# A change to a kernel

A Trainium2 kernel in raw Bass. Each change is traced through the code before it is run; then its result is given, and at the end why.

## The inputs

From the reference program:

~~~python
kernel_name = 'mk_lm_tower_d2_tok_ids768_r4_0ce7c9'
~~~

The reference program's inputs, by name, type and shape:

~~~text
x: int32 [4, 1024]
L0_tok_weight: float32 [192, 50257]
L0_attn_W_qkv: float32 [12, 16, 48]
L0_attn_b_qkv: float32 [12, 48]
L0_attn_W_out: float32 [192, 192]
L0_attn_b_out: float32 [192]
L0_ffn_router_w: float32 [192, 8]
L0_ffn_router_b: float32 [8]
L0_ffn_w1: float32 [8, 192, 512]
L0_ffn_w2: float32 [8, 192, 512]
L0_ffn_w3: float32 [8, 512, 192]
L1_attn_w_qkv: float32 [576, 192]
L1_attn_b_qkv: float32 [576]
L1_attn_w_proj: float32 [192, 192]
L1_attn_b_proj: float32 [192]
L1_attn_projection: float32 [64, 16]
L1_ffn_w_router: float32 [8, 192]
L1_ffn_expert_bias: float32 [8]
L1_ffn_Wg: float32 [8, 384, 192]
L1_ffn_Wu: float32 [8, 384, 192]
L1_ffn_Wd: float32 [8, 192, 384]
L1_ffn_sg: float32 [384, 192]
L1_ffn_su: float32 [384, 192]
L1_ffn_sd: float32 [192, 384]
~~~

## The kernel

This version passes the check below. Parts that the changes do not touch are left out, as marked.

~~~python
from contextlib import ExitStack, contextmanager
import numpy as np
import concourse.bass as bass
from concourse import mybir
F32 = mybir.dt.float32
BF16 = mybir.dt.bfloat16
I32 = mybir.dt.int32
U32 = mybir.dt.uint32
ALU = mybir.AluOpType
ACT = mybir.ActivationFunctionType
AX = mybir.AxisListType
P = 128
D = 192
DB = D - P
B, S = 4, 1024
T = B * S
NT = T // P
CT = 4
CHUNK = CT * P
TB = S // P
H, HD = 12, 16
GH = 4
NG = H // GH
GD = GH * HD
# ... lines 25 to 27 left out
PARTS = 3
Q_STACK = (0, 0, 1, 1, 0, 2)
K_STACK = (0, 1, 0, 1, 2, 0)
MAIN = DB // HD
LEAST = -3.0e38
MAX_ROW = (len(Q_STACK) - MAIN) * HD
# ... lines 34 to 36 left out
START = 1
CHUNKS = NT // CT
# ... lines 39 to 41 left out
class Semaphores:
# ... lines 43 to 55 left out
    def make_ready(self, eng):
        for sem in self.waiting:
            eng.sem_inc(sem, START)
# ... lines 59 to 61 left out
def numbered(names, n):
    return [f"{name}{i}" for name in names.split() for i in range(n)]
class Chain:
    def __init__(self, eng, sem, per_turn=0, turn=0):
        self.eng, self.sem, self.base, self.n, self.per_turn = eng, sem, turn * per_turn, 0, per_turn
    def __call__(self, ins):
        self.n += 1
        ins.then_inc(self.sem, 1)
        self.eng.wait_ge(self.sem, START + self.base + self.n)
def sems(new_sem, names):
    return {n: new_sem(n) for n in names.split()}
def layer_norm_stats(nc, dve, link, tiles, stats, mv, var_eps, var_ready):
    dve.nop(nofuse=True)
    for j, tile in enumerate(tiles):
# ... lines 76 to 82 left out
def layer_norm_apply(nc, link, tiles, normed, mv, var_eps, std, tmp):
    link(nc.vector.reciprocal(tmp, std))
    link(nc.vector.tensor_tensor(tmp, tmp, var_eps, ALU.mult))
    link(nc.vector.tensor_tensor(tmp, tmp, std, ALU.add))
    link(nc.vector.tensor_scalar(tmp, tmp, 0.5, None, ALU.mult))
    link(nc.vector.reciprocal(tmp, tmp))
    for j, tile in enumerate(tiles):
        last = nc.vector.tensor_scalar(normed[:, j, :], tile, mv[:, j, 0:1], tmp[:, j:j + 1],
                                       ALU.subtract, ALU.mult)
# ... lines 92 to 102 left out
def main_rows_of(odd):
    return slice(odd * DB, (odd + 1) * DB)
def rest_rows_of(odd):
    return slice(odd * DB, odd * DB + MAX_ROW + 1)
def load_stack(eng, s, b, g, which, odd):
    main, rest, order = ((s.q_main, s.q_rest, Q_STACK), (s.k_main, s.k_rest, K_STACK))[which]
    for k, part in enumerate(order):
        stack, row = (main, odd * DB + k * HD) if k < MAIN else (rest, odd * DB + (k - MAIN) * HD)
        src = s.qk_parts[which, part, bass.ds(b * D + g * GD, GD), :].rearrange("(s u r) t -> u r s t", u=2, r=HD)
        eng.dma_start(stack[row:row + HD, g, :, :], src[odd]).then_inc(s.loaded[g], 16)
STACK_LOADS = 4 * len(Q_STACK)
def load_stacks(eng, s, b, g):
# ... lines 115 to 120 stand in the diff
        def sb(name, shape, dt=F32):
            return ctx.enter_context(nc.sbuf_tensor("ep_" + name, shape, dt))
        h, v_nat, ps = s.h, s.v_nat, s.psum
        ids = sb("ids", [P, NT], I32)
        w_a = sb("w_a", [P, 2, P])
        w_b = sb("w_b", [DB, P])
        wv_a = sb("wv_a", [P, D])
        wv_b = sb("wv_b", [DB + 1, D])
        bias = sb("bias", [P, 3])
        first_root = sb("first_root", [P, 1])
        stats = sb("stats", [P, 2, CT, 6])
        mv = sb("mv", [P, 2, CT, 2])
        var_eps = sb("var_eps", [P, 2, CT])
        std = sb("std", [P, 2, CT])
        tmp = sb("tmp", [P, 2, CT])
        xn = sb("xn", [P, 2, CT, D])
        xt_a = sb("xt_a", [P, 2, CHUNK])
        xt_b = sb("xt_b", [DB + 1, 2, CHUNK])
        rest = sb("rest", [P, 2, 3, CHUNK])
# ... lines 140 to 147 stand in the diff
        @block.gpsimd
        def _(pool):
            nc.gpsimd.memset(s.ident[:], 0.0).then_inc(m["ep_pool_link"], 1)
            pool.wait_ge(m["ep_pool_link"], START + 1)
            nc.gpsimd.affine_select(out=s.ident[:], in_=s.ident[:], compare_op=ALU.not_equal, fill=1.0, base=0,
                                    pattern=[[-1, P]], channel_multiplier=1).then_inc(m["ep_ident"], 1)
            pool.wait_ge(m["ep_ids"], START + 16)
            GATHERED_AHEAD = 3
            for chunk in range(-GATHERED_AHEAD, NT // CT):
                for t in range((chunk + GATHERED_AHEAD) * CT, min((chunk + GATHERED_AHEAD + 1) * CT, NT)):
                    if t >= TB:
                        pool.wait_ge(gathered[t % TB], 16 * (t // TB))
# ... lines 160 to 166 stand in the diff
                                            ALU.subtract).then_inc(two["low"][u], 1)
        @block.sync
        def _(sp):
            sp.dma_start(ids[:], a["ids"]).then_inc(m["ep_ids"], 16)
            for dst, src in ((w_a[:], a["w0_qk_a"]), (w_b[:], a["w0_qk_b"]), (wv_a[:], a["w0_v"][0:P, :]),
                             (wv_b[:], a["w0_v"][P:D + 1, :]), (bias[:], a["b0_qk"])):
# ... lines 173 to 187 stand in the diff
                            sp.wait_ge(two["sent"][w], START + 64)
                    if 0 <= early < 4:
                        load_stack(sp, s, 0, 0, early // 2, early % 2)
        @block.vector
        def _(dve):
            nc.vector.memset(xt_b[DB:DB + 1, :, :], 1.0).then_inc(m["ep_ones"], 1)
            def norm(c):
                k, u = divmod(c, 2)
# ... lines 196 to 199 left out
                layer_norm_stats(nc, dve, link, tiles, stats[:, u], mv[:, u], var_eps[:, u], two["var"][u])
                return link, tiles
            def normalise(c, link, tiles):
                k, u = divmod(c, 2)
                dve.wait_ge(two["std"][u], START + k + 1)
                dve.wait_ge(two["xt_ps"][u], START + k)
                layer_norm_apply(nc, link, tiles, xn[:, u], mv[:, u], var_eps[:, u], std[:, u],
                                 tmp[:, u]).then_inc(two["xn"][u], 1)
# ... lines 208 to 226 stand in the diff
            nc.scalar.activation(first_root[:], s.ident[:, 0:1], ACT.Sqrt)
            act.wait_ge(m["ep_weights"], START + 80)
            act.wait_ge(m["ep_ones"], START + 1)
            def root(c):
                k, u = divmod(c, 2)
                act.wait_ge(two["var"][u], START + k + 1)
                nc.scalar.activation(std[:, u], var_eps[:, u], ACT.Sqrt).then_inc(two["std"][u], 1)
            def copy_xt(c):
                k, u = divmod(c, 2)
                act.wait_ge(two["xt_ps"][u], START + k + 1)
                act.wait_ge(two["v_ps"][u], START + 2 * k)
                nc.scalar.copy(xt_a[:, u, :], ps[:, PS_XA, :]).then_inc(two["xt"][u], 1)
                nc.scalar.copy(xt_b[0:DB, u, :], ps[0:DB, PS_XB, :]).then_inc(two["xt"][u], 1)
            def high(c, r):
                k, u = divmod(c, 2)
                act.wait_ge(m["ep_qk_ps"], START + 3 * c + r + 1)
                act.wait_ge(two["sent"][u], START + 64 * k)
                nc.scalar.activation(parts[:, u, r, 0, :], ps[:, PS_QK + r, :], ACT.Identity,
                                     bias=bias[:, r:r + 1]).then_inc(two["high"][u], 1)
            def middle(c, r):
                act.wait_ge(m["ep_rest"], START + 3 * c + r + 1)
                nc.scalar.copy(parts[:, c % 2, r, 1, :], rest[:, c % 2, r, :]).then_inc(two["middle"][c % 2], 1)
            def copy_v(c, half):
                k, u = divmod(c, 2)
                act.wait_ge(two["v_ps"][u], START + 2 * k + half + 1)
# ... lines 252 to 258 left out
            for c in range(CHUNKS):
                for r in range(3):
                    high(c, r)
                    if r == 0 and c + 2 < CHUNKS:
                        root(c + 2)
                middle(c, 0)
                if c + 1 < CHUNKS:
                    copy_xt(c + 1)
                middle(c, 1)
                copy_v(c, 0)
                middle(c, 2)
                copy_v(c, 1)
        @block.tensor
        def _(pe):
# ... lines 273 to 275 left out
            def transpose(c):
                k, u = divmod(c, 2)
                pe.wait_ge(two["xn"][u], START + k + 1)
                if c:
                    k0, u0 = divmod(c - 1, 2)
                    pe.wait_ge(two["xt"][u0], START + 2 * (k0 + 1))
                for j in range(CT):
                    nc.tensor.transpose(ps[:, PS_XA, j * P:(j + 1) * P], xn[:, u, j, 0:P], s.ident[:])
                    last = nc.tensor.transpose(ps[0:DB, PS_XB, j * P:(j + 1) * P], xn[:, u, j, P:D], s.ident[:])
                last.then_inc(two["xt_ps"][u], 1)
            transpose(0)
            for c in range(CHUNKS):
                k, u = divmod(c, 2)
                pe.wait_ge(two["xt"][u], START + 2 * (k + 1))
# ... lines 290 to 299 left out
                for half in range(2):
                    pe.wait_ge(m["ep_v_left"], START + 2 * c)
                    for j in range(2):
                        toks = slice((2 * half + j) * P, (2 * half + j + 1) * P)
# ... lines 304 to 306 left out
                    last.then_inc(two["v_ps"][u], 1)
def softmax_attention(nc, a, s):
    with ExitStack() as ctx:
# ... lines 310 to 320 left out
        v_ext = sb("v_ext", [P, NG, TB, GH, W])
        probs = sb("probs", [P, 2, GH, HALF])
        out_t = sb("out_t", [P, 2, HALF])
        half_max = sb("half_max", [P, NG, GH, TB, 2])
        row_max = sb("row_max", [P, NG, GH, TB])
        max_rows = sb("max_rows", [GH * TB, NG, P], BF16)
# ... lines 327 to 331 left out
        max_dram = nc.dram_tensor("max_rows_dram", [NG, GH * TB, P], BF16, kind="Internal").ap()
        def per_group(name):
            return [new_sem(f"sa_{name}{g}") for g in range(NG)]
# ... lines 335 to 345 left out
        GROUPS = B * NG
# ... lines 347 to 355 left out
        before = pairs_of(0, 0, PAIRS) + pairs_of(1, 0, 2) + ["rows"] + pairs_of(1, 2, AHEAD)
# ... lines 357 to 376 left out
        place = {u: i for i, u in enumerate(order)}
# ... lines 378 to 380 left out
            r, k = turn(place[unit])
            return ring_free[r], START + k + 1
        def load_max(sp, g, b):
            sp.dma_start(max_dram[g], max_rows[:, g, :]).then_inc(max_stored[g], 16)
            sp.wait_ge(max_stored[g], START + 16 * (b + 1))
            rows = max_dram[g].rearrange("(o s u k) t -> u o s (k t)", o=1, u=2, k=TB)
            for odd in range(2):
                row = odd * DB + MAX_ROW
# ... lines 389 to 396 stand in the diff
            sp.wait_ge(rows_taken, START + 1)
            load_max(sp, 0, 0)
            for n in range(GROUPS - 1):
                b, g = divmod(n, NG)
                sp.wait_ge(*taken(("rows", n + 1)))
                load_max(sp, (n + 1) % NG, (n + 1) // NG)
                if b + 1 < B:
                    sp.wait_ge(scores_done[g], START + 2 * STEPS * (b + 1))
                    for u in range(2):
                        sp.wait_ge(s.parts_sent[u], START + 4 * 16 * (b + 2))
                    load_stacks(sp, s, b + 1, g)
        @block.gpsimd
        def _(pool):
# ... lines 410 to 414 left out
            for odd in range(2):
                row = odd * DB + MAX_ROW
                nc.gpsimd.memset(k_rest[row:row + 1, :, :, :], 1.0).then_inc(ones_row, 1)
# ... lines 418 to 433 left out
            def extend_v(n):
                b, g = divmod(n, NG)
                pool.wait_ge(pv_done[g], START + STEPS * b)
                src = v_nat[:, b * TB:(b + 1) * TB, g * GD:(g + 1) * GD]
                nc.gpsimd.tensor_copy(v_ext[:, g, :, :, 0:HD], src.rearrange("p t (s d) -> p t s d", s=GH)
                                      ).then_inc(v_ready[g], 1)
            def divide(n, half):
                b, g = divmod(n, NG)
# ... lines 442 to 447 left out
            for n in range(NG):
                extend_v(n)
            router_constants()
            for n in range(GROUPS):
                for half in range(2):
                    divide(n, half)
                if n + NG < GROUPS:
                    extend_v(n + NG)
            pool.wait_ge(out_done, START + 2 * GROUPS)
        @block.vector
        def _(dve):
            def maximum(unit, r, k):
                n, hd, qt, half = unit[1:]
                dve.wait_ge(ring_full[r], START + k + 1)
                nc.vector.tensor_reduce(half_max[:, n % NG, hd, qt, half:half + 1], ps[:, 4 + r, :], AX.X,
                                        ALU.max).then_inc(ring_free[r], 1)
            def combine(n, written):
                for sem, count in written:
                    dve.wait_ge(sem, count)
                g = n % NG
# ... lines 468 to 487 left out
            newest = {n: max(i for i, u in enumerate(order) if u[:2] == ("max", n)) for n in range(1, GROUPS)}
            combine_at = {min(newest[n] + SLOTS, place[("rows", n)]): n for n in newest}
            invert_at = {place[u] + 2 * PER: u[1:] for u in order if u[0] == "out"}
            for i, unit in enumerate(order):
# ... lines 492 to 503 left out
        def _(act):
            def exps(n, st):
                b, g = divmod(n, NG)
                for pair in range(2):
                    act.wait_ge(scores_done[g], START + 2 * STEPS * b + 2 * st + pair + 1)
                    if pair == 0 and (n > 0 or st >= 2):
                        pn, pst = (n, st - 2) if st >= 2 else (n - 1, STEPS + st - 2)
                        act.wait_ge(pv_done[pn % NG], START + STEPS * (pn // NG) + pst + 1)
                    nc.scalar.activation(probs[:, st % 2, 2 * pair:2 * pair + 2, :], ps[:, 2 * pair:2 * pair + 2, :],
                                         ACT.Exp, scale=SCALE0).then_inc(exp_done[g], 1)
            def copy_out(n, half):
                act.wait_ge(pv_done[n % NG], START + STEPS * (n // NG) + TB * (half + 1))
# ... lines 516 to 521 left out
            def take_rows(n, r, k):
                act.wait_ge(ring_full[r], START + k + 1)
                if n >= NG:
                    act.wait_ge(max_stored[n % NG], START + 16 * (n // NG))
                nc.scalar.activation(max_rows[:, n % NG, :], ps[0:GH * TB, 4 + r, 0:P], ACT.Identity, scale=-1.0
# ... lines 527 to 552 left out
            for i, (n, st) in enumerate(steps):
# ... lines 554 to 563 left out
        def _(pe):
            def scores(n, st, pair):
                b, g = divmod(n, NG)
# ... lines 567 to 570 left out
                if (n, st) != (0, 0):
                    pn, pst = (n, st - 1) if st else (n - 1, STEPS - 1)
                    pe.wait_ge(exp_done[pn % NG], START + 2 * STEPS * (pn // NG) + 2 * pst + pair + 1)
                keys, queries = slice(kt * P, (kt + 1) * P), slice(half * HALF, (half + 1) * HALF)
# ... lines 575 to 583 left out
            def produce(unit, r, k):
                kind, n = unit[0], unit[1]
                b, g = divmod(n, NG)
# ... lines 587 to 607 left out
            def times_v(n, st):
                b, g = divmod(n, NG)
# ... lines 610 to 619 left out
            def differences_of(i, n, p, qt):
# ... lines 621 to 629 left out
                bank, queries = 4 * (i % 2), slice(qt * P, (qt + 1) * P)
# ... lines 631 to 657 left out
            for i, (n, st) in enumerate(steps):
# ... lines 659 to 667 left out
def close_attention(nc, a, s):
    with ExitStack() as ctx:
# ... lines 670 to 675 left out
        rows_ta = sb("rows_ta", [P, 2, CHUNK])
        rows_tb = sb("rows_tb", [DB + 1, 2, CHUNK])
        x2_t = sb("x2_t", [P, 2, 2, CHUNK])
# ... lines 679 to 681 left out
        std = sb("std", [P, 2, CT])
        tmp = sb("tmp", [P, 2, CT])
        weights = s.out_weights
# ... lines 685 to 687 left out
        rows_act, var, std_done, x2_act, x2_dve, added = (new_sem("ca_" + n) for n in (
            "rows_act", "var", "std", "x2_act", "x2_dve", "added"))
        block = ctx.enter_context(nc.Block(no_gpsimd_drain=True))
        PS_A, PS_B, PS_O, PS_XA, PS_XB, PS_L = 0, 1, 2, 4, 5, 6
        def tiles_of(c, first=0, n=CT):
            return slice(c * CT + first, c * CT + first + n)
        def x2_cols(u, w, rows_of=slice(0, P), j=0, n=CHUNK):
            return x2_t[rows_of, u, w, j:j + n]
        @block.sync
        def _(sp):
            for dst, src in s.expert_weights:
                sp.dma_start(dst, src).then_inc(s.experts_loaded, 16)
# ... lines 700 to 708 left out
        def _(dve):
# ... lines 710 to 712 left out
            def copy_x2(c):
# ... lines 714 to 716 left out
                rows_of = slice(0, DB)
# ... lines 718 to 723 left out
            for c in range(CHUNKS):
# ... lines 725 to 734 left out
                layer_norm_stats(nc, dve, link, tiles, stats[:, u], mv[:, u], var_eps[:, u], var)
                dve.wait_ge(std_done, START + c + 1)
                layer_norm_apply(nc, link, tiles, attn[:, tiles_of(c), :], mv[:, u], var_eps[:, u], std[:, u],
# ... lines 738 to 743 left out
        def _(act):
# ... lines 745 to 757 left out
            for c in range(CHUNKS):
# ... lines 759 to 762 left out
                act.wait_ge(var, START + c + 1)
                nc.scalar.activation(std[:, c % 2], var_eps[:, c % 2], ACT.Sqrt).then_inc(std_done, 1)
            copy_x2(CHUNKS - 1)
        @block.tensor
        def _(pe):
            pe.wait_ge(weights, START + 64)
            pe.wait_ge(ones, START + 2)
            def transposes(src, bank_a, bank_b):
                for j in range(CT):
                    nc.tensor.transpose(ps[:, bank_a, j * P:(j + 1) * P], src[:, j, 0:P], s.ident[:])
                    last = nc.tensor.transpose(ps[0:DB, bank_b, j * P:(j + 1) * P], src[:, j, P:D], s.ident[:])
# ... lines 774 to 784 left out
            def project_out(c):
# ... lines 786 to 789 left out
                for half in range(2):
                    for j in range(2):
                        toks = slice((2 * half + j) * P, (2 * half + j + 1) * P)
# ... lines 793 to 796 left out
            def compute_logits(c):
# ... lines 798 to 802 left out
                for j in range(CT):
                    dst = ps[:, PS_L, j * E:(j + 1) * E]
                    rows_of = slice(0, RB)
                    nc.tensor.matmul(dst, x2_cols(u, 0, slice(0, P), j * P, P), wr_a[:], start=True, stop=False)
# ... lines 807 to 820 left out
class SharedExpert:
    PARTS = F1 // P
    LOADS = 6
    def __init__(self, a, sb, new_sem, work):
        self.xt = sb("xt", [P, 2, T])
# ... lines 826 to 829 left out
        self.silu, self.up, self.g = (work[:, i * 2 * CHUNK:(i + 1) * 2 * CHUNK].rearrange("p (u c) -> p u c", u=2)
                                      for i in range(3))
        self.y = work[:, 6 * CHUNK:6 * CHUNK + CT * D]
# ... lines 833 to 847 left out
def shared_up(nc, pe, s, n):
    sh, ps = s.shared, s.psum
    chunk, f = divmod(n, sh.PARTS)
    gate, up = (ps[:, bank, :] for bank in sh.banks(n)[:2])
    x = [sh.xt[:, w, chunk * CHUNK:(chunk + 1) * CHUNK] for w in range(2)]
    cols = slice(f * P, (f + 1) * P)
    LOW, HIGH = slice(0, DB), slice(DB, P)
    pe.wait_ge(*sh.multiplied(n))
    nc.tensor.matmul(gate, sh.up_a[:, 0, cols], x[0], start=True, stop=False)
    nc.tensor.matmul(up, sh.up_a[:, 1, cols], x[1], start=True, stop=False)
    nc.tensor.matmul(gate, sh.up_b[HIGH, cols], x[1][HIGH], start=False, stop=True).then_inc(sh.gate_ps, 1)
    nc.tensor.matmul(up, sh.up_b[LOW, cols], x[0][LOW], start=False, stop=True).then_inc(sh.up_ps, 1)
def shared_down(nc, pe, s, n):
    sh, ps = s.shared, s.psum
    chunk, f = divmod(n, sh.PARTS)
    y = sh.banks(n)[2]
    if f == 0:
        pe.wait_ge(sh.y_copied, START + 2 * chunk)
# ... lines 866 to 883 left out
def shared_add(nc, dve, s, chunk):
    sh, ps = s.shared, s.psum
    y = sh.banks(chunk * sh.PARTS)[2]
    dve.wait_ge(sh.down_done, START + sh.PARTS * (chunk + 1))
    for half in range(2):
        tiles = s.h[:, chunk * CT + 2 * half:chunk * CT + 2 * half + 2, :]
# ... lines 890 to 894 left out
def route(nc, a, s, layer, k_top):
    with ExitStack() as ctx:
# ... lines 897 to 952 left out
        def _(sp):
            if layer == 1:
                sp.dma_start(bias[:], a["b1_expert"]).then_inc(m["bias"], 16)
                for dst, src in s.expert_weights:
                    sp.dma_start(dst, src).then_inc(s.experts_loaded, 16)
            s.semaphores.make_ready(sp)
        @block.gpsimd
        def _(pool):
# ... lines 961 to 968 left out
            def add_y(chunk):
                sh = s.shared
                pool.wait_ge(sh.y_copied, START + 2 * (chunk + 1))
# ... lines 972 to 1012 left out
        def _(act):
# ... lines 1014 to 1020 left out
            def copy_y(chunk):
                sh = s.shared
                act.wait_ge(sh.down_done, START + sh.PARTS * (chunk + 1))
                act.wait_ge(sh.y_added, START + chunk - CHUNK0)
# ... lines 1025 to 1048 left out
        def _(dve):
# ... lines 1050 to 1054 left out
            nc.vector.tensor_tensor(shifted[:], s.logits[:], over(top[:].unsqueeze(2), te),
                                    ALU.subtract).then_inc(m["shifted"], 1)
# ... lines 1057 to 1110 left out
            if layer == 0:
                for u in range(2):
                    dve.wait_ge(s.x_saved[u], START + 16 * B)
# ... lines 1114 to 1147 left out
def experts(nc, a, s, layer, k_top, x_tokens, y_rows, out):
    with ExitStack() as ctx:
# ... lines 1150 to 1161 left out
        xt = sb("xt", [P, 2, 2, P])
# ... lines 1163 to 1185 left out
        def _(pool):
# ... lines 1187 to 1209 left out
            for u in range(2):
                pool.wait_ge(s.x_saved[u], START + 16 * B)
# ... lines 1212 to 1226 left out
        def _(sp):
# ... lines 1228 to 1239 left out
            if layer == 0:
                for dst, src in s.relu_loads(a):
                    sp.dma_start(dst, src).then_inc(s.relu_weights, 16)
                for dst, src in s.out_loads(a, 1):
                    sp.dma_start(dst, src).then_inc(s.out_weights, 16)
# ... lines 1245 to 1256 left out
        def _(act):
            def copy_x(k):
                act.wait_ge(x_ps, START + k + 1)
                act.wait_ge(up_ps, START + 2 * k)
                nc.scalar.copy(xt[:].rearrange("p u v c -> p (u v c)"), ps[:, PS_X, :]).then_inc(xt_done, 1)
# ... lines 1262 to 1289 left out
        def _(dve):
# ... lines 1291 to 1296 left out
            def take_y(k, u):
# ... lines 1298 to 1300 left out
                nc.vector.tensor_copy(to_rows[:, u:u + 1], s.slot_rows[:, bass.ds(2 * k + u, 1)]).then_inc(y_done, 1)
# ... lines 1302 to 1353 left out
            for n in behind:
                shared_product(nc, dve, s, n)
                chunk, f = divmod(n, SharedExpert.PARTS)
# ... lines 1357 to 1367 left out
        def _(pe):
# ... lines 1369 to 1388 left out
            def half_rows(k):
                pe.wait_ge(xt_done, START + k + 1)
                pe.wait_ge(w_b_done, START + 2 * (k + 1))
                for u in range(2):
                    if not isinstance(k, int) or k > 0:
                        pe.wait_ge(g_done, START + 2 * (k - 1) + u + 1)
                    for c in range(FC):
                        cols = slice(c * P, (c + 1) * P)
# ... lines 1397 to 1451 left out
def relu_attention_and_close(nc, a, s, y_rows):
    with ExitStack() as ctx:
# ... lines 1454 to 1475 left out
        std = sb("std", [P, 2, CT])
        tmp = sb("tmp", [P, 2, CT])
        xn = sb("xn", [P, 2, CT, D])
        xt = sb("xt", [P, 2, 2, CHUNK])
# ... lines 1480 to 1504 left out
        weights, out_weights = s.relu_weights, s.out_weights
        (halved, zeroed, chain, mixing, mixed, mixed_first, var, ln_std, normed, xt_full, xt_done, accumulated, ctx_copied,
         context_ready) = (new_sem("ra_" + n) for n in (
             "halved", "zeroed", "chain", "mixing", "mixed", "mixed_first", "var", "std", "normed", "xt_full", "xt",
# ... lines 1509 to 1527 left out
        closing = [("ct", B - 1, 0)]
# ... lines 1529 to 1533 left out
        for n, unit in enumerate(order + closing):
# ... lines 1535 to 1544 left out
        def _(sp):
            def load_rows(c):
# ... lines 1547 to 1550 left out
                sp.dma_start(rows[:, c % 2], y_rows[c * CHUNK:(c + 1) * CHUNK, :].rearrange("(t p) d -> p t d", p=P)
# ... lines 1552 to 1555 left out
            for dst, src in sh.loads:
                sp.dma_start(dst, src).then_inc(sh.loaded, 16)
# ... lines 1558 to 1563 left out
        def _(pool):
            def close_experts(c):
                u = c % 2
                pool.wait_ge(landed[u], START + 16 * (c // 2 + 1))
                chunk = slice(c * CT, (c + 1) * CT)
                nc.gpsimd.tensor_copy(rounded[:], rows[:, u]).then_inc(mixing, 1)
                pool.wait_ge(mixing, START + 2 * (c - 2) + 1)
                nc.gpsimd.tensor_tensor(rows[:, u], rounded[:], s.gate[:, 0, chunk].unsqueeze(2).to_broadcast([P, CT, D]),
                                        ALU.mult).then_inc(mixing, 1)
                pool.wait_ge(mixing, START + 2 * (c - 2) + 2)
                nc.gpsimd.tensor_tensor(h[:, chunk, :], h[:, chunk, :], rows[:, u], ALU.add).then_inc(mixed, 1)
# ... lines 1575 to 1580 left out
        def _(dve):
# ... lines 1582 to 1585 left out
            def close_experts(c):
                dve.wait_ge(landed[c % 2], START + 16)
                chunk = slice(c * CT, (c + 1) * CT)
                link(nc.vector.tensor_copy(rounded_first[:], rows[:, c % 2]))
                link(nc.vector.tensor_tensor(rows[:, c % 2], rounded_first[:], s.gate[:, 0, chunk].unsqueeze(2).to_broadcast(
                    [P, CT, D]), ALU.mult))
                nc.vector.tensor_tensor(h[:, chunk, :], h[:, chunk, :], rows[:, c % 2], ALU.add).then_inc(mixed_first, 1)
            def tiles_of(c):
                return [h[:, c * CT + j, :] for j in range(CT)]
            def statistics(c):
# ... lines 1596 to 1601 left out
                layer_norm_stats(nc, dve, link, tiles_of(c), stats[:, u], mv[:, u], var_eps[:, u], var)
            def normalise(c):
# ... lines 1604 to 1607 left out
                layer_norm_apply(nc, link, tiles_of(c), xn[:, u], mv[:, u], var_eps[:, u], std[:, u],
# ... lines 1609 to 1632 left out
            def read_context(b):
# ... lines 1634 to 1637 left out
                halves = [(lo, slice(lo * M_FEAT, (lo + 1) * M_FEAT), slice(lo * HD, (lo + 1) * HD)) for lo in range(HEADS)]
                for lo, part, cols in halves:
                    last = nc.vector.tensor_copy(k_sums[part], got[part, 1, :, cols])
                link(last)
                for lo, part, cols in halves:
# ... lines 1643 to 1645 left out
                for lo, part, cols in halves:
                    for p in range(PH):
                        at = (HEADS * p + lo) * V1
                        nc.vector.tensor_copy(context[part, :, p, at + HD:at + V1], k_sums[part, p::PH, 0:1])
                        last = nc.vector.tensor_tensor(context[part, :, p, at:at + HD], got[part, 0, p::PH, cols],
# ... lines 1651 to 1692 left out
            read_context(B - 1)
# ... lines 1694 to 1711 left out
        def _(act):
            nc.scalar.activation(first_root[:], s.ident[:, 0:1], ACT.Sqrt)
            def root(c):
                u = c % 2
                act.wait_ge(var, START + c + 1)
                nc.scalar.activation(std[:, u], var_eps[:, u], ACT.Sqrt).then_inc(ln_std, 1)
            def copy_xt(c, w):
                act.wait_ge(xt_full, START + 2 * c + w + 1)
                nc.scalar.copy(xt[:, c % 2, w, :], ps[:, PS_X, :]).then_inc(xt_done, 1)
# ... lines 1721 to 1735 left out
            def copy_rows(c):
                if c >= 2:
                    act.wait_ge(*full(("po", c - 2, 1)))
                for i, dst in enumerate((rows_ta[:, c % 2, :], rows_tb[0:DB, c % 2, :])):
# ... lines 1740 to 1742 left out
            def copy_x2(c):
                for w in range(2):
                    unit = ("x2", c, w)
                    act.wait_ge(*full(unit))
                    nc.scalar.copy(sh.xt[:, w, c * CHUNK:(c + 1) * CHUNK], ps[:, bank(unit), :]
# ... lines 1748 to 1803 left out
        def _(pe):
# ... lines 1805 to 1808 left out
            def transpose(c, w):
                pe.wait_ge(normed, START + c + 1)
                pe.wait_ge(xt_done, START + 2 * c + w)
                for j in range(CT):
                    last = nc.tensor.transpose(ps[:, PS_X, j * P:(j + 1) * P], xn[:, c % 2, j, w * DB:w * DB + P],
                                               s.ident[:])
                last.then_inc(xt_full, 1)
            def project_qk(c):
# ... lines 1817 to 1820 left out
                x = [xt[:, c % 2, w, :] for w in range(2)]
                nc.tensor.matmul(dst[0], w_full[:, 0, :], x[0], start=True, stop=False)
                nc.tensor.matmul(dst[1], w_full[:, 1, :], x[1], start=True, stop=False)
                nc.tensor.matmul(dst[0], w_half[HIGH, 0, :], xt[HIGH, c % 2, 1, :], start=False, stop=True
                                 ).then_inc(ring_full[bank(units[0])], 1)
                nc.tensor.matmul(dst[1], w_half[LOW, 1, :], xt[LOW, c % 2, 0, :], start=False, stop=True
                                 ).then_inc(ring_full[bank(units[1])], 1)
                nc.tensor.matmul(dst[2], w_half[HIGH, 2, :], xt[HIGH, c % 2, 1, :], start=True, stop=False)
                nc.tensor.matmul(dst[2], w_full[:, 2, :], x[0], start=False, stop=True
                                 ).then_inc(ring_full[bank(units[2])], 1)
            def project_v(c):
# ... lines 1832 to 1834 left out
                for n in range(2):
                    cols = slice(n * D, (n + 1) * D)
                    e, o = slice(2 * n * P, (2 * n + 1) * P), slice((2 * n + 1) * P, (2 * n + 2) * P)
                    nc.tensor.matmul(even[:, cols], xt[:, c % 2, 0, e], wv_full[:, 0, :], start=True, stop=False)
                    nc.tensor.matmul(odd[:, cols], xt[:, c % 2, 1, o], wv_full[:, 1, :], start=True, stop=False)
                    last = [nc.tensor.matmul(even[:, cols], xt[HIGH, c % 2, 1, e], wv_half[HIGH, :],
                                             start=False, stop=True),
                            nc.tensor.matmul(odd[:, cols], xt[LOW, c % 2, 0, o], wv_half[LOW, :],
# ... lines 1843 to 1845 left out
            def of_pair(p, k):
                if p < PA:
                    rows_of = slice(p * R, (p + 1) * R)
                    return rows_of, feat_a[rows_of, p * P:(p + 1) * P], 1 if k else 0
                i = p - PA
                rows_of = slice(k * DB + i * R, k * DB + (i + 1) * R)
# ... lines 1852 to 1860 left out
            def k_features(c):
                for r in range(3):
                    pe.wait_ge(*left(("qk", c, r)))
                for pairs in (range(PA), range(PA, PAIRS)):
                    claim([("kf", c, p) for p in pairs])
                    for j in range(CT):
                        toks = slice(j * P, (j + 1) * P)
# ... lines 1868 to 1874 left out
            def accumulate(c):
                b, u = divmod(c, 2)
# ... lines 1877 to 1884 left out
                for j in range(CT):
                    first, final = u == 0 and j == 0, u == 1 and j == CT - 1
                    toks = slice(j * P, (j + 1) * P)
# ... lines 1888 to 1903 left out
            def outputs(c):
                b, u = divmod(c, 2)
# ... lines 1906 to 1908 left out
                for i in range(2):
                    unit = ("out", c, i)
                    claim([unit])
                    for j in range(2):
                        toks = slice((2 * i + j) * P, (2 * i + j + 1) * P)
                        for p in range(PAIRS):
                            half, n = divmod(p, PH)
# ... lines 1916 to 1919 left out
            def transpose_tiles(src, units, cols):
                claim(units)
                for j in range(CT):
                    for unit, part in zip(units, cols):
                        ins = nc.tensor.transpose(ps[0:part.stop - part.start, bank(unit), j * P:(j + 1) * P],
                                                  src[:, j, part], s.ident[:])
                        if j == CT - 1:
                            ins.then_inc(ring_full[bank(unit)], 1)
            def transpose_rows(c):
                for i in range(2):
                    pe.wait_ge(*left(("out", c, i)))
                transpose_tiles(attn[:, c % 2 * CT:(c % 2 + 1) * CT, :], close_units(c, ["rows"]),
                                (slice(0, P), slice(P, D)))
            def transpose_x2(c):
                pe.wait_ge(x2_done, START + c + 1)
                transpose_tiles(x2[:, c % 2], close_units(c, ["x2"]), (slice(0, P), slice(DB, D)))
            def project_out(c):
                if c == 0:
                    pe.wait_ge(out_weights, START + 128)
# ... lines 1939 to 1941 left out
                for i in range(2):
                    unit = ("po", c, i)
                    claim([unit])
                    for j in range(2):
                        toks = slice((2 * i + j) * P, (2 * i + j + 1) * P)
# ... lines 1947 to 1950 left out
            def compute_logits(c):
# ... lines 1952 to 1955 left out
                for j in range(CT):
                    toks = slice(c * CHUNK + j * P, c * CHUNK + (j + 1) * P)
                    dst = ps[:, bank(unit), j * E:(j + 1) * E]
                    nc.tensor.matmul(dst, sh.xt[:, 0, toks], wr_a[:], start=True, stop=False)
                    last = nc.tensor.matmul(dst, sh.xt[HIGH, 1, toks], wr_b[HIGH], start=False, stop=True)
# ... lines 1961 to 1993 left out
            pe.wait_ge(ctx_copied, START + B)
            shared_up(nc, pe, s, 0)
            turn_context(B - 1)
# ... lines 1997 to 2021 left out
class Stores:
# ... lines 2023 to 2029 left out
    def relu_loads(self, a):
        wq, wv = a["w1_qk"], a["w1_v"]
        LOW, HIGH = slice(0, DB), slice(DB, P)
# ... lines 2033 to 2042 left out
    def out_loads(self, a, layer):
        w, router = a[f"w{layer}_out"], a[f"w{layer}_router"]
        low = self.wr_b[DB:P] if layer else self.wr_b[0:DB + 1]
        return ((self.wo_a[:], w[0:P, :]), (self.wo_b[:], w[P:D + 1, :]), (self.wr_a[:], router[0:P, :]),
                (low, router[P:, :]))
class RouterConstants:
    def __init__(self, sb):
        self.expert_up = sb("expert_up", [P, E])
        self.block = sb("block_f", [P, blocks_of(2)])
        self.slot = sb("slot_f", [P, P])
        self.row_up = sb("row_up", [P, 2 * NT])
# ... lines 2054 to 2064 stand in the diff
             + ["sa_" + n for n in ("inv_done", "out_done", "v_init", "ones_row", "constants", "negated", "lowest",
                                    "differences", "plain", "relus", "joined", "rows_turned", "rows_taken")],)
CLOSE = (["ca_" + n for n in ("ones", "chain", "rows_ps", "rows_act", "out_ps", "var", "std", "x2", "x2_ps", "x2_act",
                              "x2_dve", "logits_ps", "logits", "added")],)
def route_names(layer):
    return ([f"ro{layer}_{n}" for n in ("chain", "shifted", "exps", "chosen", "ranks", "bias", "blocks_found",
                                        "lanes_set", "tiles_set", "slots_found", "table")],)
def experts_names(layer):
    names = [f"ex{layer}_{n}" for n in ("x_ps", "xt", "half", "gate_ps", "silu", "up_ps", "g", "y_ps", "y", "w_a",
                                        "w_b", "tokens_taken")]
    if layer == 1:
        names += numbered("ex_landed", 4) + ["ex_mixed", "ex_out_stored", "ex_mixing", "ex_gates"]
    return names, numbered(f"ex{layer}_x_landed ex{layer}_y_scattered", 2)
RELU = (["ra_" + n for n in ("halved", "zeroed", "chain", "mixing", "mixed", "mixed_first", "var", "std", "normed",
                             "xt_full", "xt", "accumulated", "ctx_copied", "context_ready")]
        + ["rc_" + n for n in ("ones", "chain", "var", "std", "x2")] + numbered("ra_landed", 2)
        + numbered("ra_ring_full ra_ring_free", 6),)
# ... lines 2082 to 2095 left out
def tower(nc, a, out):
    with ExitStack() as ctx:
# ... lines 2098 to 2111 left out
        s.qk_parts = scratch("qk_parts", [2, PARTS, B * D, S], BF16)
        s.x_tokens = [scratch(f"x_tokens{i}", [T, D]) for i in range(2)]
        y_rows = [scratch(f"y_rows{i}", [(i + 1) * T + 2 * P, D]) for i in range(2)]
        s.out_tiles(sb)
        s.router = RouterConstants(sb)
        s.relu_tiles(sb)
        sem = s.semaphores = Semaphores(nc)
        lasting = sem.take(LASTING)
        sem.following = sem.take(*EMBED)
        engines = (nc.sync, nc.scalar, nc.vector, nc.tensor)
        for n, started in enumerate(lasting + sem.waiting):
            engines[n % len(engines)].sem_inc(started, START)
# ... lines 2124 to 2130 stand in the diff
              nc.sbuf_tensor("k_main", [P, NG, GH // 2, S], BF16) as s.k_main,
              nc.sbuf_tensor("k_rest", [P, NG, GH // 2, S], BF16) as s.k_rest,
              nc.sbuf_tensor("qk_split", [P, 2, 3, PARTS, CHUNK], BF16) as s.qk_split):
            sem.ahead(*ATTENTION)
            embed_and_project(nc, a, s)
            sem.ahead(*CLOSE)
            softmax_attention(nc, a, s)
        with expert_weights(nc, a, s, 0):
            sem.ahead(*route_names(0))
            close_attention(nc, a, s)
            sem.ahead(*experts_names(0))
            route(nc, a, s, 0, 1)
            sem.ahead(*RELU)
            experts(nc, a, s, 0, 1, s.x_tokens[0], y_rows[0], out)
        with ExitStack() as layer:
            def shared_sb(name, shape):
                return layer.enter_context(nc.sbuf_tensor("sh_" + name, shape, F32))
            s.work = shared_sb("work", [P, H * CHUNK])
            s.shared = SharedExpert(a, shared_sb, sem, s.work)
            free = s.work[:, 6 * CHUNK + CT * D:]
# ... lines 2151 to 2156 left out
            s.x_saved = [sem(f"x1_saved{u}") for u in range(2)]
            sem.ahead(*route_names(1))
            relu_attention_and_close(nc, a, s, y_rows[0])
            with expert_weights(nc, a, s, 1):
                sem.ahead(*experts_names(1))
                route(nc, a, s, 1, 2)
                sem.ahead()
                experts(nc, a, s, 1, 2, s.x_tokens[1], y_rows[1], out)
        nc.clear_and_free_semaphores(sem.stage + lasting)
        nc.all_engine_barrier()
def _layouts(x, L0_tok_weight, L0_attn_W_qkv, L0_attn_b_qkv, L0_attn_W_out, L0_attn_b_out, L0_ffn_router_w,
# ... lines 2168 to 2176 left out
    for hd in range(H):
        at = slice(hd * HD, (hd + 1) * HD)
# ... lines 2179 to 2219 left out
def kernel(**inputs):
# ... lines 2221 to 2229 left out
    return r.results[0]["out"].reshape(B, S, D)
~~~

## The check

Each version is built for the chip and then run in the instruction-level simulator with its race detector on. The run must end, and the outputs must be finite and agree with the reference within bounds. A version can fail by a data race, a semaphore race, a deadlock, NaN or inf, wrong values, a read of memory that it has not written, or a refusal by the build. The simulator fills memory that was never written with NaN and refuses most reads of bytes that still belong to an earlier tile. The race detector takes semaphore waits and drains, with what follows from them, as order. Queue order serves between TensorE's matmuls and transposes, except in the row-tile case below; on another engine it does not order a compute instruction's write after an earlier compute instruction's read, whatever the distance. It also counts as data races, when nothing orders them, two engines on one PSUM bank and 32-partition quadrant, reads included; two matmuls from different row tiles of one tiling mode into one bank and quadrant; and two Pool instructions in which different Q7 cores both read or both write the same 16 partitions, the cores being counted from each operand's start partition. A wait on an engine's compute instruction covers its earlier compute instructions. Most reads of SBUF or PSUM bytes last written under another tensor's name are refused, padding included.

## Change 1, to the kernel above

~~~diff
--- before.py
+++ after.py
@@ -115,6 +115,16 @@
     for which in range(2):
         for odd in range(2):
             load_stack(eng, s, b, g, which, odd)
+def send_parts(sp, s, b, u):
+    sp.wait_ge(s.parts_low[u], START + 2 * (b + 1))
+    sp.wait_ge(s.parts_last_low[u], START + b + 1)
+    cols = slice(u * CHUNK, (u + 1) * CHUNK)
+    for r, (src, which, row) in enumerate(((slice(0, P), 0, 0), (slice(0, P), 1, 0),
+                                           (slice(0, DB), 0, P), (slice(DB, P), 1, P))):
+        n = src.stop - src.start
+        dst = s.qk_parts[which, :, bass.ds(b * D + row, n), cols]
+        sp.dma_start(dst.rearrange("c r t -> r c t"),
+                     s.qk_split[src, u, min(r, 2), :, :]).then_inc(s.parts_sent[u], 16)
 def embed_and_project(nc, a, s):
     with ExitStack() as ctx:
         new_sem = s.semaphores
@@ -140,8 +150,8 @@
         parts = s.qk_split
         m = sems(new_sem, "ep_ids ep_weights ep_ones ep_ident ep_qk_ps ep_v_left ep_link ep_pool_link ep_rest")
         two = {n: [new_sem(f"ep_{n}{u}") for u in range(2)] for n in
-               ("var", "std", "xn", "xt_ps", "xt", "v_ps", "high", "middle", "low")}
-        two["sent"] = s.parts_sent
+               ("var", "std", "xn", "xt_ps", "xt", "v_ps", "high", "middle")}
+        two["sent"], two["low"], two["last_low"] = s.parts_sent, s.parts_low, s.parts_last_low
         gathered = [new_sem(f"ep_gathered{t}", start=0) for t in range(TB)]
         block = ctx.enter_context(nc.Block(no_gpsimd_drain=True))
         PS_XA, PS_XB, PS_QK, PS_V = 0, 1, 2, 5
@@ -160,7 +170,7 @@
                     pool.indirect_dma_start(out=h[:, t, :], out_offset=None, in_=a["table"],
                                             in_offset=bass.IndirectOffsetOnAxis(ap=ids[:, t:t + 1], axis=0)
                                             ).then_inc(gathered[t % TB], 16)
-                for r in range(3 if chunk >= 0 else 0):
+                for r in range(2 if chunk >= 0 else 0):
                     k, u = divmod(chunk, 2)
                     pool.wait_ge(two["middle"][u], START + 3 * k + r + 1)
                     nc.gpsimd.tensor_tensor(parts[:, u, r, 2, :], rest[:, u, r, :], parts[:, u, r, 1, :],
@@ -173,15 +183,8 @@
                 sp.dma_start(dst, src).then_inc(m["ep_weights"], 16)
             s.semaphores.make_ready(sp)
             for b in range(B):
-                for u in range(2):
-                    sp.wait_ge(two["low"][u], START + 3 * (b + 1))
-                    cols = slice(u * CHUNK, (u + 1) * CHUNK)
-                    for r, (src, which, row) in enumerate(((slice(0, P), 0, 0), (slice(0, P), 1, 0),
-                                                           (slice(0, DB), 0, P), (slice(DB, P), 1, P))):
-                        n = src.stop - src.start
-                        dst = s.qk_parts[which, :, bass.ds(b * D + row, n), cols]
-                        sp.dma_start(dst.rearrange("c r t -> r c t"),
-                                     parts[src, u, min(r, 2), :, :]).then_inc(two["sent"][u], 16)
+                for u in range(2 if b + 1 < B else 1):
+                    send_parts(sp, s, b, u)
                     early = 2 * b + u - 3
                     if early == 0:
                         for w in range(2):
@@ -208,19 +211,30 @@
             def remainder(c, r):
                 k, u = divmod(c, 2)
                 dve.wait_ge(two["high"][u], START + 3 * k + r + 1)
-                dve.wait_ge(two["low"][u], START + 3 * k)
+                if r < 2:
+                    dve.wait_ge(two["low"][u], START + 2 * k)
+                else:
+                    dve.wait_ge(two["last_low"][u], START + k)
                 nc.vector.scalar_tensor_tensor(rest[:, u, r, :], ps[:, PS_QK + r, :], bias[:, r:r + 1],
                                                parts[:, u, r, 0, :], ALU.add, ALU.subtract).then_inc(m["ep_rest"], 1)
+            def last_low(c):
+                k, u = divmod(c, 2)
+                dve.wait_ge(two["middle"][u], START + 3 * k + 3)
+                nc.vector.tensor_tensor(parts[:, u, 2, 2, :], rest[:, u, 2, :], parts[:, u, 2, 1, :],
+                                        ALU.subtract).then_inc(two["last_low"][u], 1)
             dve.wait_ge(m["ep_weights"], START + 80)
             for c in range(2):
                 normalise(c, *norm(c))
             for c in range(CHUNKS):
                 following = norm(c + 2) if c + 2 < CHUNKS else None
                 remainder(c, 0)
+                if c:
+                    last_low(c - 1)
                 remainder(c, 1)
                 if following:
                     normalise(c + 2, *following)
                 remainder(c, 2)
+            last_low(CHUNKS - 1)
         @block.scalar
         def _(act):
             act.wait_ge(m["ep_ident"], START + 1)
@@ -389,8 +403,9 @@
                 sp.dma_start(q_rest[row:row + 1, g, :, :], rows[odd]).then_inc(max_loaded[g], 16)
         @block.sync
         def _(sp):
-            for g in range(1, NG):
-                load_stacks(sp, s, 0, g)
+            load_stacks(sp, s, 0, 1)
+            send_parts(sp, s, B - 1, 1)
+            load_stacks(sp, s, 0, 2)
             for dst, src in s.out_loads(a, 0):
                 sp.dma_start(dst, src).then_inc(s.out_weights, 16)
             s.semaphores.make_ready(sp)
@@ -2054,11 +2069,11 @@
         self.lane = sb("lane", [P, 1])
         self.all_ones = sb("all_ones", [P, P])
         self.before_me = sb("before_me", [P, P])
-LASTING = (numbered("stacks_loaded", NG) + numbered("ep_sent x0_saved x1_saved", 2) + ["out_weights", "relu_weights"]
+LASTING = (numbered("stacks_loaded", NG) + numbered("ep_sent ep_low ep_last_low x0_saved x1_saved", 2) + ["out_weights", "relu_weights"]
            + ["experts0_loaded", "experts1_loaded"]
            + ["sh_" + n for n in ("loaded", "gate_ps", "up_ps", "silu", "up_left", "g", "down", "y_copied", "y_added")])
 EMBED = (["ep_" + n for n in ("ids", "weights", "ones", "ident", "qk_ps", "v_left", "link", "pool_link", "rest")]
-         + numbered("ep_var ep_std ep_xn ep_xt_ps ep_xt ep_v_ps ep_high ep_middle ep_low", 2),
+         + numbered("ep_var ep_std ep_xn ep_xt_ps ep_xt ep_v_ps ep_high ep_middle", 2),
          numbered("ep_gathered", TB))
 ATTENTION = (numbered("sa_max_stored sa_max_loaded sa_v_ready sa_scores_done sa_exp_done sa_pv_done sa_max_done", NG)
              + numbered("sa_ring_full sa_ring_free", 3) + numbered("sa_out_copied", 2)
@@ -2124,7 +2139,8 @@
         nc.all_engine_barrier()
         s.out_weights, s.relu_weights = sem("out_weights"), sem("relu_weights")
         s.loaded = [sem(f"stacks_loaded{g}") for g in range(NG)]
-        s.parts_sent = [sem(f"ep_sent{u}") for u in range(2)]
+        s.parts_sent, s.parts_low, s.parts_last_low = (
+            [sem(f"ep_{n}{u}") for u in range(2)] for n in ("sent", "low", "last_low"))
         with (nc.sbuf_tensor("v_nat", [P, NT, D], F32) as s.v_nat,
               nc.sbuf_tensor("q_main", [P, NG, GH // 2, S], BF16) as s.q_main,
               nc.sbuf_tensor("q_rest", [P, NG, GH // 2, S], BF16) as s.q_rest,
~~~

### Trace

1. The hunks in order.
   - `send_parts`: the batch-half store of `qk_split` to `qk_parts`, waiting on `parts_low` (2 per turn) and `parts_last_low` (1 per turn).
   - `two`: `low` and `last_low` now come from `s`.
   - Pool loop: r = 0, 1 only.
   - Embed sync: 7 sends instead of 8.
   - DVE: `remainder` waits are split, and `last_low(c)` is new.
   - Attention sync: the send for (b=3, u=1) sits between the stack loads of g=1 and g=2.
   - Name lists: four lasting names added, two embed names removed.
   - `tower`: three semaphore lists are looked up.

2. Names. `LASTING` holds `ep_sent0/1`, `ep_low0/1`, `ep_last_low0/1`. The tower's generator yields three lists of two under those names. The embed `two` no longer requests `low`. LASTING counts 3+10+2+2+9 = 26, EMBED 9+16+8 = 33, and ATTENTION stays under 50. The sum is far below 256. The lasting semaphores get `START` in the tower loop before `all_engine_barrier`, so every `START + n` is on the right base.

3. Pool counts. For chunk 0 (k=0,u=0) Pool waits `middle[0]` at START+1 and START+2, bringing `low[0]` to START+2. Chunk 6 (k=3) ends at START+8. `send_parts` asks for START+2(b+1), so b=0 wants 2 and b=3 wants 8. `last_low` gives one per turn and is asked for b+1. These match. `middle` still counts three per turn, and `last_low` waits for START+3k+3, the third.

4. Does `last_low(c)` read settled bytes? `rest[:,u,2,:]` is written by DVE `remainder(c,2)`, which increments `ep_rest` to 3c+3. ACT `middle(c,2)` waits for exactly that, writes `parts[:,u,2,1,:]` and increments `middle[u]`, which DVE awaits. Both inputs are covered.

5. Does its write hit a store still reading? `parts[:,u,2,2,:]` from turn k-1 is read by the DMAs on `sent[u]`. ACT `high(c,r)` waited for START+64k before, and ACT's later `middle(c,2)` carries that on to DVE. At k=1 the value is 64, four stores of 16, and no fifth store can be in flight, since turn 1's `low` follows that `high`. Closed.

6. Rewriting `rest`. `remainder(c,0)` and `(c,1)` wait for `low[u]` at START+2k, both Pool reads of the previous turn. `remainder(c,2)` waits for `last_low[u]` at START+k, the DVE read. DVE order alone does not order a write after a read. The wait is present.

7. Can the new DVE wait close a cycle? Trip c=1: `remainder(1,0)` needs `high(1,0)`, with `sent[1]` at START. Then `last_low(0)` needs `middle(0,2)`, which ACT issues before `high(1,0)`. Trip c=2: `high(2,0)` needs `sent[0]` at START+64, so SP needs `last_low[0]` at START+1, issued by DVE during c=1. Trip c=7 needs `sent[1]` at START+192, hence `last_low(5)`, issued in c=6. The final `last_low(7)` follows `remainder(7,2)`, which ACT's `middle(7,2)` answers. PE is shown waiting on nothing from `last_low`. No cycle appears.

8. The link chain: `norm(c+2)` creates a `Chain` and `normalise` continues it, with `last_low(c-1)` between. That instruction increments another semaphore, so the chain's counts stay put.

9. Legality: VectorE `tensor_tensor` takes fp32 and bf16 SBUF inputs with a bf16 SBUF output, all from partition 0, so no quadrant mismatch occurs. No PSUM is involved. The subtraction is the one Pool did.

10. Embed sync. `early` runs 0 at (1,1), 1 and 2 at b=2, 3 at (3,0). All four early loads stay. The dropped trip had early=4 and did no load.

11. The moved store. In attention SP issues `load_stacks(0,1)`, then waits for `low[1]` at START+8 and `last_low[1]` at START+4, both reachable from embed work. `qk_split` is opened in `tower` around both functions, so its bytes and name survive. Batch 3 stacks are loaded only after `parts_sent[u]` reaches START+256, that is 4·16·4, which now includes this store. That same wait ends the read of `qk_split` before the enclosing `with` closes.

12. What did the removed wait also cover? Embed's block has `no_gpsimd_drain=True`. Formerly SP waited for the last Pool work on `low[1]` inside the block. Now Pool's chunk 7 instructions, reading `rest[:,1,0:2,:]` and `parts`, may still run after it. `rest` is freed, so attention tiles may sit on it. Approximate offsets: ids through tmp take about 3.6 KB, `xn` 6144, `xt_a` 4096, `xt_b` 4096, so `rest` starts near 17.9 KB. Its u=1, r=0..1 part covers about 24050 to 28150.

13. Which attention tile covers that span? `v_ext` is 3·8·4·W·4 bytes. W is left out. `out_t` on 128 partitions for GH=4 heads suggests 32, giving 12288. `probs` is 16384 bytes, so 12288 to 28672, which would contain the span. ACT first writes `probs` after `scores_done[0]`. Those scores should need the maximum rows in `q_rest`, loaded by `load_max`, which SP issues after `send_parts` waited for `low[1]`. PE's wait for them is in left-out lines. With this placement the overlap is ordered.

14. With W=17, `half_max` would fall near 27000 and DVE could write it early, possibly before Pool finishes. PE may first wait for `ones_row`, a later Pool instruction that covers the earlier ones, but those lines are left out. This remains a possible race, not an established one. `low[1]` itself is lasting, so its late increment meets no clear.

15. Weighing. Counts, turns, reads and writes all close. The riskiest new access is Pool's undrained read of `rest` under attention's tiles. On the likely layout it is closed by `sp.wait_ge(s.parts_low[u], START + 2 * (b + 1))` ahead of `load_max`. A data race there is the main alternative. The forecast is a pass.

Verdict before the run: it passes the check (chance of passing: 77 in 100).

### Result

The version failed with a data race.

~~~text
RaceCondition: Single-core race (core 0)
WRITE(sa_probs) without proper synchronization with prior op READ(ep_rest) which is Pool instruction #54, but this WRITE is only synchronized with Pool instructions through #53.
Prior Instruction I-269 :  PL TensorTensor wait:S[ep_middle1]>=11 out=[dt.bfloat16@qk_split_set+5632:[[9216, 128], [1, 512]]] in=[dt.float32@ep_rest_set+1536:[[3072, 128], [1, 512]], dt.bfloat16@qk_split_set+5120:[[9216, 128], [1, 512]]] op=AluOpType.subtract  update:S[ep_low1]++1
Current Instruction I-3217 : ACT Activation wait:S[sa_differences]>=3 out=[dt.float32@sa_probs_set+2048:[[4096, 128], [1, 1024]]] in=[dt.float32@psum_set+2048:[[4096, 128], [1, 1024]], 0, 1, 0] func=ActivationFunctionType.Relu  update:S[sa_relus]++1
~~~

## Trying a fix

Step 12 found this fault, which step 13 wrongly dismissed. Instruction #54, waiting `ep_middle1` >= 11, is Pool's r=0 subtraction of chunk 7, reading `ep_rest` from 1536. ACT's Relu write to `sa_probs`, after `sa_differences` >= 3, is ordered only through #53. Embed must restore the final `low[1]` wait.

~~~diff
--- before.py
+++ after.py
@@ -192,4 +192,5 @@
                     if 0 <= early < 4:
                         load_stack(sp, s, 0, 0, early // 2, early % 2)
+            sp.wait_ge(two["low"][1], START + 2 * B)
         @block.vector
         def _(dve):
~~~

`low[1]` reaches START + 8 with Pool's r=1 subtraction of chunk 7, so SP's wait before leaving the embed block covers both late reads, as the old send did. Pool needs no later send: ACT's `high(7, r)` asks only for START + 192. The last store stays in attention. The remaining risk is DVE's undelayed `last_low(7)` read of `rest`, likely covered at the block's end, since the message names only Pool as undrained. Chance of passing: 88 in 100.

The patched version passed the check.

The run confirms that the wait on `low[1]` closes the reported race; the version was not run on a chip. The patch cures the fault. SP now leaves the embed block only after Pool's last subtraction, while the last store stays moved. That this holds ACT back too rests on the end of the block joining the engines, whose code is not printed; the old wait leaned on the same thing. The same wait at the end of Pool's own program is another place. The forecast's "the message names only Pool as undrained" is false: the message speaks only of missing order, and `no_gpsimd_drain=True` shows the missing drain.

## Why change 1 failed

The deciding rule comes from the check, and the Trainium skill's overview agrees: engines run in parallel and only semaphores order them. Before the change, the wait for `low[1]` at `START + 3 * (b + 1)` on SP's last trip protected these bytes inside the embed block. A chip is exposed too: a late Pool read would take Relu data into the low parts. How often it loses the race is not run.

The trace in hindsight. Step 12 reached the place. Step 13 then closed it with "ACT first writes `probs` after `scores_done[0]`", checking only `exps`. The message shows another writer, a Relu from PSUM element 2048 (bank 4) into the second half of `probs`.

The printed code pointed to that path. `differences_of` sets `bank` to `4 * (i % 2)`, and the attention names include "differences" and "relus", neither tied in print to `scores_done` or `load_max`. No printed line put the missing order back for every attention tile over `rest`.

Step 14 admitted a possible race through `half_max`, yet step 15 forecast a pass. Step 15 is also false where it says that the wait ahead of `load_max` closes the overlap: the Relu write does not follow from that wait. The patched version also rules out the race of step 14, whatever W is, since Pool's reads end before SP leaves the embed block. The semaphore counts hold.

To carry over. When a wait on Pool's last work moves out of a block with `no_gpsimd_drain=True`, check which remaining wait inside it covers Pool's final reads and writes. Without one, or an explicit Pool drain, every conflicting access to a later tile over those bytes must be ordered some other way, not just the main path.
